# A change to a kernel

A Trainium2 kernel in raw Bass. Each change is traced through the code before it is run; then its result is given, and at the end why.

## The inputs

From the reference program:

~~~python
kernel_name = 'mk_adj_ffn_d1_adj_r2_6eced2'
~~~

The reference program's inputs, by name, type and shape:

~~~text
x: float32 [2048, 512]
adj: float32 [2048, 2048]
L0_ffn_shared_w1: float32 [1024, 512]
L0_ffn_shared_w2: float32 [512, 1024]
L0_ffn_expert_w1: float32 [8, 1024, 512]
L0_ffn_expert_w2: float32 [8, 512, 1024]
L0_ffn_router_w: float32 [8, 512]
L0_ffn_ln_gamma: float32 [512]
L0_ffn_ln_beta: float32 [512]
~~~

## The kernel

This version passes the check below. Parts that the changes do not touch are left out, as marked.

~~~python
from contextlib import ExitStack
import concourse.bass as bass
from concourse import mybir
ALU = mybir.AluOpType
ACT = mybir.ActivationFunctionType
F32 = mybir.dt.float32
F16 = mybir.dt.float16
BF16 = mybir.dt.bfloat16
I32 = mybir.dt.int32
I16 = mybir.dt.int16
AX_X = mybir.AxisListType.X
ds = bass.ds
P = 128
N = 2048
D = 512
F = 1024
E = 8
UNITS = E + 1
NT = N // P
DB = D // P
FB = F // P
EPS = 1e-5
QMIN = 1e-5
Z_GROUPS = [(0, 8, (0, 1, 2, 3, 4, 5, 6, 7)), (8, 4, (0, 1, 2, 3)), (12, 4, (0, 1, 4, 5))]
Y_GROUPS = [(0, 6), (6, 6), (12, 4)]
G0_COLS = Z_GROUPS[0][1] * P
REST = N - G0_COLS
UNROLL = 4
A_SCALE = 256.0
U_SCALE = 16.0
CHUNK = 1024
CHUNKS = UNITS * F * D // (P * CHUNK)
ROUNDS = 4
ROUND_STEPS = 2 * NT // ROUNDS
EARLY = 6
EARLY_W1 = 2
EARLY0 = CHUNKS - ROUNDS * EARLY
MACROS = 12
STEPS = len(Y_GROUPS) * NT // MACROS
IDLE = 8
MIXED = 4
ROUTED_TILES = N // P + E - 1
TILES = NT + ROUTED_TILES
BASE_W = D + 1
RING = 6
AHEAD = RING - 1
PAD = N
ROUTE_TILE = 12
def build(nc, x, adj, adj_t, w1, w2, router_t, gamma, beta, out):
    with ExitStack() as ctx:
        def sb(name, shape, dt):
            return ctx.enter_context(nc.sbuf_tensor(name, shape, dt))
        def sem(name):
            return ctx.enter_context(nc.semaphore(name))
        x1_dram = nc.dram_tensor("x1_scratch", [N, D], F32, kind="Internal").ap()
        h_dram = nc.dram_tensor("h_scratch", [N + P, 2 * D], F16, kind="Internal").ap()
        base_dram = nc.dram_tensor("base_scratch", [N + P, BASE_W], F32, kind="Internal").ap()
        s2_dram = nc.dram_tensor("s2_scratch", [UNITS, D], F32, kind="Internal").ap()
# ... lines 59 to 62 left out
        HALF = REST // 2
# ... lines 64 to 66 left out
        a_in = region[:, o:o + 4 * 2 * N].bitcast(F32).rearrange("p (b n) -> p b n", b=4); o += 8 * N
        t_in = region[:, o:o + 2 * 2 * N].bitcast(F32).rearrange("p (b n) -> p b n", b=2)
# ... lines 69 to 71 left out
        xhat = zreg[:, :].bitcast(F32).rearrange("p (t d) -> p t d", t=NT)
# ... lines 73 to 79 left out
        HL = Y_GROUPS[0][1] * P
# ... lines 81 to 93 left out
        SLOTS = 4
# ... lines 95 to 98 left out
        part = [work[:, 0:2 * HALF], work[:, 2 * HALF:4 * HALF], hb[:, 0, :], hb[:, 1, :]]
        part = [v.rearrange("p (h n) -> p h n", h=2) for v in part]
# ... lines 101 to 107 left out
        mv4 = sb("mv4", [P, UNROLL, 2], F32)
        r4 = sb("r4", [P, 4, UNROLL], F32)
# ... lines 110 to 113 left out
        power = sb("power", [P, UNROLL], F32)
# ... lines 115 to 126 left out
        def late(shape, dt=F32):
            n = 1
            for v in shape:
                n *= v
            words = n if dt != F16 else n // 2
            v = zf[:, taken[0]:taken[0] + words]
            taken[0] += words
            v = v.bitcast(dt) if dt != F32 else v
            return v.rearrange("p (a b) -> p a b", a=shape[0]) if len(shape) == 2 else v
# ... lines 136 to 163 left out
        before = sb("before", [P, E, E], F32)
        unit = sb("unit", [1, TILES], I32)
        bank = [ctx.enter_context(nc.psum_tensor(f"bank{i}", [P, 512], F32)) for i in range(8)]
# ... lines 167 to 175 left out
        x_in = [sem("x_in0"), sem("x_in1")]
        small_in = sem("small_in")
        a_loaded = [sem(f"a_loaded{i}") for i in range(4)]
        t_loaded = [sem(f"t_loaded{i}") for i in range(2)]
# ... lines 180 to 182 left out
        xh_seq = sem("xh_seq")
        xab_ok = sem("xab_ok")
        nm_ok = sem("nm_ok")
        xv_ok = sem("xv_ok")
        xr_ok = sem("xr_ok")
        xc_ok = sem("xc_ok")
        xn_ok = sem("xn_ok")
        sum_ok = sem("sum_ok")
        rest_ok = sem("rest_ok")
        shi_ok = sem("shi_ok")
        slo_ok = sem("slo_ok")
        deg_seq = sem("deg_seq")
        deg_ok = sem("deg_ok")
        deg_root = sem("deg_root")
        dinv_ok = sem("dinv_ok")
        uhi_ok = sem("uhi_ok")
# ... lines 199 to 270 left out
        adj_j = adj.rearrange("(j p) n -> j p n", p=P)
        adjt_j = adj_t.rearrange("(j p) n -> j p n", p=P)
        x_t = x.rearrange("(t p) d -> p t d", p=P)
# ... lines 274 to 276 left out
        XOPS = 2 * UNROLL
        LN_OPS = 3
        WOPS = 3
        EARLY_CHUNKS = ROUNDS * EARLY + 2 * EARLY_W1
        SHARED_CHUNKS = EARLY_CHUNKS + 4 * STEPS
        S2_FROM = (CHUNKS - 32, 0, 0)
        def slot_count(n, b):
            return (n - b) * 8
        def early_count(rnd):
            return EARLY if rnd < 2 else EARLY + EARLY_W1
        def early(rnd, s):
            if isinstance(rnd, int) and rnd < 2:
                return EARLY * rnd + s, 2, EARLY0 + EARLY * rnd + s
            q = 2 * EARLY + (EARLY + EARLY_W1) * (rnd - 2) + s
            return (q, 1, EARLY_W1 * (rnd - 2) + s) if s < EARLY_W1 else (q, 2, EARLY0 + EARLY * rnd + s - EARLY_W1)
        def early_at(q):
            rnd = 0
            while q >= early_count(rnd):
                q -= early_count(rnd)
                rnd += 1
            return early(rnd, q)
        def by_dma(q):
            return isinstance(q, int) and q < EARLY_CHUNKS and q % 2 == 1
        def turn_count(q):
            return q // 2 + 1 if isinstance(q, int) and q < EARLY_CHUNKS else q + 1 - EARLY_CHUNKS // 2
        def turn_bank(q, b):
            return q // 2 % 2 if isinstance(q, int) and q < EARLY_CHUNKS else b
        def later(g, m, s):
            q = EARLY_CHUNKS + STEPS * m + s
            if s == STEPS - 1:
                return q, 2, m
            if isinstance(m, int) and m == MIXED and s == STEPS - 2:
                return q, 2, EARLY0 - 1
            before = m <= MIXED if isinstance(m, int) else g == 0
            return q, 1, (2 * EARLY_W1 if before else 2 * EARLY_W1 - 1) + (STEPS - 1) * m + s
        block = ctx.enter_context(nc.Block())
        @block.sync
        def _(sp):
            def load_a(j, s, first):
                if not first:
                    sp.wait_ge(slo_ok, j - 3)
                sp.dma_start(a_in[:, s, :], adj_j[ds(j, 1), :, :].rearrange("a p n -> (a p) n")).then_inc(a_loaded[s], 16)
                if not (first and s < 2):
                    sp.wait_ge(rest_ok, j - 1)
                sp.dma_start(t_in[:, s % 2, :], adjt_j[ds(j, 1), :, :].rearrange("a p n -> (a p) n")
                             ).then_inc(t_loaded[s % 2], 16)
            load_a(0, 0, True)
            sp.dma_start(xhat[:, 0:UNROLL, :], x_t[:, 0:UNROLL, :]).then_inc(x_in[0], 16)
            def load_x(batch):
                sp.dma_start(xhat[:, ds(UNROLL * batch, UNROLL), :], x_t[:, ds(UNROLL * batch, UNROLL), :]
                             ).then_inc(x_in[1], 16)
            load_a(1, 1, True)
            load_x(1)
            for s in range(2, UNROLL):
                load_a(s, s, True)
            with sp.Fori(1, NT // UNROLL - 1) as i:
                for s in range(UNROLL):
                    load_a(UNROLL * i + s, s, False)
                    if s == 0:
                        load_x(i + 1)
            for s in range(UNROLL):
                load_a(NT - UNROLL + s, s, False)
            sp.dma_start(gb[:, 0, :], gamma.rearrange("(a d) -> a d", a=1).to_broadcast([P, D])).then_inc(small_in, 16)
            sp.dma_start(gb[:, 1, :], beta.rearrange("(a d) -> a d", a=1).to_broadcast([P, D])).then_inc(small_in, 16)
            sp.dma_start(rt[:, :, :], router_t.rearrange("(b p) e -> p b e", p=P)).then_inc(small_in, 16)
            def turn(q):
                q, kind, c = early_at(q)
                dst = (w1t if kind == 1 else w2t)[:, ds(c * CHUNK, CHUNK)]
                sp.wait_ge(tern_ok, q + 1)
                sp.dma_start(dst.bitcast(I16).rearrange("p (k r) -> p k r", r=P), steps16[:, q % 2, :], transpose=True
                             ).then_inc(turned, 16)
            def load_early(rnd, s):
                q, kind, c = early(rnd, s)
                if q >= 3:
                    sp.wait_ge(tern_ok, q - 2)
                    if by_dma(q - 3):
                        turn(q - 3)
                if kind == 1:
                    sp.dma_start(raw_early[q % 3].rearrange("p (a d) -> p a d", a=2),
                                 w1_c[c, :, :, :]).then_inc(early_loaded[q % 3], 16)
                else:
                    sp.dma_start(raw_early[q % 3], w2_c[c, :, :]).then_inc(early_loaded[q % 3], 16)
            def load_w(chunk, b):
                q, kind, c = chunk
                sp.wait_ge(tern_ok, q - 1)
                if kind == 1:
                    sp.dma_start(raw[:, b, :].rearrange("p (a d) -> p a d", a=2),
                                 w1_c[ds(c, 1), :, :, :].rearrange("c p b d -> (c p) b d")).then_inc(raw_loaded[b], 16)
                else:
                    sp.dma_start(raw[:, b, :], w2_c[ds(c, 1), :, :].rearrange("c p f -> (c p) f")
                                 ).then_inc(raw_loaded[b], 16)
# ... lines 368 to 370 left out
            def macro(g, m, first):
# ... lines 372 to 385 left out
                if g == 0:
                    if first:
                        sp.wait_ge(z_acc, 3)
                    sp.dma_start(xg_r[:, ds(3 * m, 3), :], x_t[:, ds(3 * m, 3), :]).then_inc(xg_in, 16)
            sp.wait_ge(z_acc, 1)
            def columns_of(n):
                return ht[n % RING].rearrange("p (k t) -> p k t", t=P)
            def load_shared(n):
                if n >= RING:
                    sp.wait_ge(m1_ok, n - RING + 1)
                    sp.wait_ge(r_ok, n - RING + 1)
                elif n >= 4:
                    sp.wait_ge(tr_ok, 2 * CHUNKS - EARLY_CHUNKS // 2)
                else:
                    sp.wait_ge(p2_step, 2 * NT + 2 * n + 2)
                sp.wait_ge(h_stored[n % 2], 16 * (n // 2) + 16)
                sp.dma_start(columns_of(n), h_dram[n * P:(n + 1) * P, :], transpose=True).then_inc(ht_in[n % RING], 16)
            def load_routed(n):
                sp.wait_ge(hrow_got[n % SLOTS], 16 * ((n - NT) // SLOTS) + 16)
                sp.wait_ge(m1_ok, n - RING + 1)
                sp.dma_start(columns_of(n), hslot[n % SLOTS], transpose=True).then_inc(ht_in[n % RING], 16)
# ... lines 407 to 434 left out
            def load_scale(n, b):
                u = sp.value_load(unit[0:1, ds(n, 1)], min_val=0, max_val=UNITS - 1)
                sp.wait_ge(y_ok, n - 1)
                sp.dma_start(s2bc[:, b, :], s2_dram[ds(u, 1), :].to_broadcast([P, D])).then_inc(s2_in[b], 16)
# ... lines 439 to 446 left out
        def _(pool):
            def pool_wait(s, value):
                pool.wait_ge(s, value)
                pool.sem_inc(pool_waits, 1)
            nc.gpsimd.memset(ident[:], 0.0).then_inc(const0, 1)
            nc.gpsimd.memset(ident2[:], 0.0).then_inc(const0, 1)
            nc.gpsimd.memset(ones[:], 1.0).then_inc(const0, 1)
            nc.gpsimd.memset(before[:, :, :], 1.0).then_inc(const0, 1)
            nc.gpsimd.memset(s2[:, :], 0.0).then_inc(const0, 1)
            pool.wait_ge(const0, 5)
            nc.gpsimd.affine_select(out=ident[:], in_=ident[:], compare_op=ALU.not_equal, fill=1.0, base=0,
                                    pattern=[[-1, P]], channel_multiplier=1).then_inc(consts, 1)
            nc.gpsimd.affine_select(out=ident2[:], in_=ident2[:], compare_op=ALU.not_equal, fill=2.0 * A_SCALE,
                                    base=0, pattern=[[-1, P]], channel_multiplier=1).then_inc(consts, 1)
            nc.gpsimd.affine_select(out=tri[:], in_=ones[:], compare_op=ALU.is_gt, fill=0.0, base=0,
                                    pattern=[[1, P]], channel_multiplier=-1).then_inc(consts, 1)
            nc.gpsimd.memset(unit[:, 0:NT], 0).then_inc(consts, 1)
            nc.gpsimd.memset(power[:, :], -0.5).then_inc(consts, 1)
            nc.gpsimd.affine_select(out=before[:, :, :], in_=before[:, :, :], compare_op=ALU.is_gt, fill=0.0, base=0,
                                    pattern=[[1, E], [-1, E]], channel_multiplier=0).then_inc(consts, 1)
            nc.gpsimd.iota(first_of[:, :], pattern=[[-1, E]], base=E, channel_multiplier=0,
                           allow_small_or_imprecise_dtypes=True).then_inc(consts, 1)
            pool.wait_ge(consts, 7)
            def x_root(batch):
                pool.wait_ge(xv_ok, batch + 1)
                nc.gpsimd.tensor_tensor(r4[:, 1, :], r4[:, 0, :], power[:, :], ALU.pow).then_inc(xr_ok, 1)
            def degree_root(j, b):
                pool.wait_ge(deg_ok, j + 1)
                nc.gpsimd.tensor_tensor(dv[:, b, 3:4], dv[:, b, 2:3], power[:, 0:1], ALU.pow).then_inc(deg_root, 1)
            degree_root(0, 0)
            x_root(0)
            with pool.Fori(0, NT // UNROLL - 1) as i:
                for s in range(UNROLL):
                    degree_root(UNROLL * i + s + 1, (s + 1) % 2)
                x_root(i + 1)
            for s in range(UNROLL - 1):
                degree_root(NT - UNROLL + s + 1, (s + 1) % 2)
            def norm_pair(t, alone=False):
                for r in range(2):
                    pool.wait_ge(ln_var, t + r + 1)
                    nc.gpsimd.tensor_tensor(rb[:, :, 1], rb[:, :, 0], power[:, 0:2], ALU.pow).then_inc(ln_root, 1)
                for b in range(2):
                    pool.wait_ge(ln_normed, t + b + 1)
                    nc.gpsimd.tensor_tensor(xb[:, b, :], xb[:, b, :], gb[:, 0, :], ALU.mult).then_inc(h_seq, 1)
                    pool.wait_ge(h_seq, t + b + 1)
                    nc.gpsimd.tensor_tensor(xb[:, b, :], xb[:, b, :], gb[:, 1, :], ALU.add).then_inc(h_ok, 1)
                for b in range(2):
                    if alone:
                        pool.wait_ge(h_ok, t + b + 1)
                        pool.wait_ge(h_stored[b], slot_count(t + b, b))
                        nc.gpsimd.tensor_copy(hb[:, b, 0:D], xb[:, b, :]).then_inc(hhi_ok, 1)
                    pool.wait_ge(hhi_ok, t + b + 1)
                    nc.gpsimd.tensor_tensor(hb[:, b, D:2 * D], xb[:, b, :], hb[:, b, 0:D],
                                            ALU.subtract).then_inc(hlo_ok, 1)
                for b in range(2):
                    pool_wait(hlo_ok, t + b + 1)
                    pool.dma_start(h_dram[ds((t + b) * P, P), :], hb[:, b, :]).then_inc(h_stored[b], 16)
            pool.wait_ge(small_in, 48)
            with pool.Fori(0, Y_GROUPS[2][0] // 2) as i:
                norm_pair(2 * i)
            norm_pair(12, True)
            norm_pair(14, True)
            pool.wait_ge(hlo_ok, NT)
            for b in range(2):
                pool.wait_ge(h_stored[b], 16 * NT // 2)
            nc.gpsimd.memset(zero_row, 0.0).then_inc(zero_ok, 1)
            pool.wait_ge(zero_ok, 1)
            pool.dma_start(h_dram[N:N + P, :], zero_row[:, 0:D].bitcast(F16)).then_inc(pads_stored, 16)
            pool.dma_start(base_dram[N:N + P, :], zero_row).then_inc(pads_stored, 16)
            nc.gpsimd.iota(tile_no, pattern=[[1, ROUTED_TILES]], base=0, channel_multiplier=0,
                           allow_small_or_imprecise_dtypes=True).then_inc(route_consts, 1)
            nc.gpsimd.iota(tok_pad, pattern=[[P, NT]], base=-PAD, channel_multiplier=1,
                           allow_small_or_imprecise_dtypes=True).then_inc(route_consts, 1)
            pool.wait_ge(tr_ok, 2 * CHUNKS - EARLY_CHUNKS // 2)
            nc.gpsimd.iota(lane_no, pattern=[[1, P], [0, NT]], base=0, channel_multiplier=0,
                           allow_small_or_imprecise_dtypes=True).then_inc(route_consts, 1)
            pool.wait_ge(pads_stored, 32)
            pool.wait_ge(lst_ok, 1)
            def tokens(n):
                return bass.IndirectOffsetOnAxis(ap=lst[:, n - NT:n - NT + 1], axis=0)
            def gather_h(n):
                if n >= NT + SLOTS:
                    pool_wait(ht_in[(n - SLOTS) % RING], 16 * ((n - SLOTS) // RING) + 16)
                pool.indirect_dma_start(out=hslot[n % SLOTS], out_offset=None, in_=h_dram,
                                        in_offset=tokens(n)).then_inc(hrow_got[n % SLOTS], 16)
            def gather_base(n):
                pool.indirect_dma_start(out=base_t[:, n % 2, :], out_offset=None, in_=base_dram,
                                        in_offset=tokens(n)).then_inc(base_got[n % 2], 16)
            def scatter(n):
                pool_wait(y_ok, n + 1)
                pool.indirect_dma_start(out=out, out_offset=tokens(n), in_=o_t[:, n % 2, :], in_offset=None,
                                        bounds_check=N - 1, oob_is_err=False).then_inc(out_stored[n % 2], 16)
            for n in range(NT, NT + SLOTS):
                gather_h(n)
            pool.wait_ge(gate_stored, 16)
            for b in range(2):
                pool_wait(y_stored[b], 16 * NT // 2)
# ... lines 544 to 552 left out
            for b in range(2):
                pool.wait_ge(out_stored[b], 16 * ((ROUTED_TILES + 1 - b) // 2))
        @block.scalar
        def _(act):
            def high_s(j, b, first):
                act.wait_ge(sum_ok, j + 1)
                if not first:
                    act.wait_ge(p1_step, j - 1)
                    act.wait_ge(slo_ok, j - 1)
                nc.scalar.activation(hl_z[:, b % 2, 0, :], a_in[:, b, 0:G0_COLS], ACT.Copy, scale=A_SCALE).then_inc(shi_ok, 1)
            def high_u(i, s):
                j = UNROLL * i + s
                xj = xhat[:, ds(j, 1), :].rearrange("p a d -> p (a d)")
                act.wait_ge(xc_ok, i + 1)
                nc.scalar.activation(xj, xj, ACT.Identity, bias=r4[:, 3, s:s + 1], scale=r4[:, 2, s:s + 1]).then_inc(xn_ok, 1)
                act.wait_ge(dinv_ok, j + 1)
                act.wait_ge(xn_ok, j + 1)
                nc.scalar.activation(u_hi[:, ds(j * D, D)], xj, ACT.Copy, scale=dinv[:, ds(j, 1)]).then_inc(uhi_ok, 1)
            def x_moment(batch, k):
                s = k % UNROLL
                n = 2 * UNROLL * (batch - 1) + k
                if k == 0:
                    act.wait_ge(x_in[1], 16 * batch)
                if not (isinstance(batch, int) and batch == 1 and k == 0):
                    act.wait_ge(xab_ok, n)
                xt = xhat[:, ds(UNROLL * batch + s, 1), :].rearrange("p a d -> p (a d)")
                if k < UNROLL:
                    nc.scalar.activation(junk[:, :], xt, ACT.Copy, accum_out=xsum[:, 0, s:s + 1]).then_inc(xab_ok, 1)
                else:
                    act.wait_ge(nm_ok, batch + 1)
                    nc.scalar.activation(junk[:, :], xt, ACT.Square, bias=mv4[:, s, 0:1],
                                         accum_out=xsum[:, 1, s:s + 1]).then_inc(xab_ok, 1)
            BEFORE = {3: (6, 7)}
            AFTER = {0: (0, 1, 2), 1: (3,), 2: (4, 5)}
            def stream_round(i, last):
                for s in range(UNROLL):
                    if not last:
                        for k in BEFORE.get(s, ()):
                            x_moment(i + 1, k)
                    high_s(UNROLL * i + s, s, isinstance(i, int) and i == 0 and s < 2)
                    high_u(i, s)
                    if not last:
                        for k in AFTER.get(s, ()):
                            x_moment(i + 1, k)
            for i in range(NT // UNROLL):
                stream_round(i, i == NT // UNROLL - 1)
            def part_high(k):
                if k < 2:
                    act.wait_ge(rest_ok, NT)
                    act.wait_ge(p1_step, NT - 1)
                elif k >= 4:
                    act.wait_ge(rest_step, k - 3)
                nc.scalar.activation(part[k % 4][:, 0, :], kept[:, k // NT, k % NT, :], ACT.Copy,
                                     scale=A_SCALE).then_inc(parthi_ok, 1)
            def z_high(g):
                t0, count, banks = Z_GROUPS[g]
                act.wait_ge(z_acc, g + 1)
                for k in range(count):
                    nc.scalar.activation(z_hi[:, t0 + k, :], acc[banks[k]], ACT.Copy,
                                         scale=dinvz[:, t0 + k:t0 + k + 1]).then_inc(zhi_ok, 1)
            def sums(chunk, b, src, first=False):
                q, kind, c = chunk
                if not first:
                    act.wait_ge(tern_ok, q - 1)
                for a in range(2):
                    if not (isinstance(q, int) and q == 0 and a == 0):
                        act.wait_ge(abs_ok, 2 * q + a)
                    nc.scalar.activation(junk[:, :], src[:, a * D:(a + 1) * D], ACT.Abs,
                                         accum_out=asum[:, b, a:a + 1]).then_inc(abs_ok, 1)
            def store_w(chunk, b):
                q, kind, c = chunk
                dst = (w1t if kind == 1 else w2t)[:, ds(c * CHUNK, CHUNK)]
                if by_dma(q):
                    act.wait_ge(turned, 16 * (q // 2) + 16)
                    nc.scalar.activation(dst, dst.bitcast(I16), ACT.Sign).then_inc(wt_ok, 1)
                    return
                act.wait_ge(tr_ok, turn_count(q))
                nc.scalar.activation(dst, pst16[turn_bank(q, b)], ACT.Sign).then_inc(wt_ok, 1)
# ... lines 631 to 634 left out
            LAG = 3
# ... lines 636 to 690 left out
            def h_high(t, b):
                act.wait_ge(h_ok, t + 1)
                if not (isinstance(t, int) and t < 2):
                    act.wait_ge(h_stored[b], slot_count(t, b))
                nc.scalar.activation(hb[:, b, 0:D], xb[:, b, :], ACT.Copy).then_inc(hhi_ok, 1)
            def store_x1(g, xg):
                t0, count = Y_GROUPS[g]
                for k in range(0, count, 2):
                    act.wait_ge(x1_ok, t0 + k + 2)
                    act.dma_start(x1_t[:, t0 + k:t0 + k + 2, :], xg[:, k:k + 2, :]).then_inc(x1_stored, 16)
            s2_rows = s2_dram.rearrange("u (c k r) -> k (u c) r", k=4, r=32)
            def store_s2(part, c0, c1, base):
                act.wait_ge(s2t_ok, part + 1)
                for k in range(4):
                    act.dma_start(s2_rows[k, c0:c1, :], s2t[32 * k + c0 - base:32 * k + c1 - base, :]
                                  ).then_inc(s2_stored[part], 16)
            store_w(early(ROUNDS - 1, early_count(ROUNDS - 1) - LAG), (EARLY_CHUNKS - LAG) % 2)
            act.wait_ge(rest_step, 2 * NT - 2)
# ... lines 709 to 731 left out
            def tile(n, b, lead):
                for half in range(2):
                    act.wait_ge(pre_ok, 2 * n + half + 1)
                    if lead >= 1:
                        act.wait_ge(h1lo_ok, 2 * n + half - 1)
                    cols = slice(half * 512, half * 512 + 512)
                    nc.scalar.activation(h1[:, cols], pre[:, cols], ACT.Silu).then_inc(h1_ok, 1)
                    if lead >= 2:
                        act.wait_ge(m2_ok, n - 1)
                    if lead == 1:
                        act.wait_ge(ln_seq, 5 * 12 + 6)
                        act.wait_ge(x1_stored, 16 * NT // 2)
                    act.wait_ge(h1_ok, 2 * n + half + 1)
                    nc.scalar.activation(h1hl[:, b, 0, cols], h1[:, cols], ACT.Copy, scale=U_SCALE).then_inc(h1hi_ok, 1)
            def shared_store(n, b):
                act.wait_ge(y_ok, n + 1)
                act.dma_start(base_dram[ds(n * P, P), 0:D], base_t[:, b, 0:D]).then_inc(y_stored[b], 16)
            def store_gate():
                act.wait_ge(gate_ok, 1)
                act.dma_start(base_dram[0:N, D:D + 1].rearrange("(t p) a -> p (t a)", p=P), gate,
                              allow_slow_non_contiguous=True).then_inc(gate_stored, 16)
            def next_base(n, b):
                act.wait_ge(y_stored[b], 8 * (n - b))
                act.dma_start(base_t[:, b, 0:D], x1_t[:, ds(n, 1), :].rearrange("p a d -> p (a d)")
                              ).then_inc(base_in[b], 16)
            def shared_tile(n, r):
                tile(n, r % 2, min(n, 2) if isinstance(n, int) else 2)
                if not (isinstance(n, int) and n < 2):
                    next_base(n, r % 2)
                if not (isinstance(n, int) and n == 0):
                    shared_store(n - 1, (r + 1) % 2)
# ... lines 763 to 782 left out
        def _(dve):
            def chained(ins, s, value):
                ins.then_inc(s, 1)
                dve.wait_ge(s, value)
            dve.wait_ge(consts, 7)
            def x_stats(batch, s):
                t = UNROLL * batch + s
                chained(nc.vector.bn_stats(st4[:, s, :], xhat[:, ds(t, 1), :].rearrange("p a d -> p (a d)")),
                        xh_seq, XOPS * batch + 2 * s + 1)
                dve.sem_inc(dve_waits, 1)
                nc.vector.bn_aggr(mv4[:, s, :], st4[:, s, :]).then_inc(xh_seq, 1)
            def x_first():
                dve.wait_ge(xh_seq, XOPS)
                nc.vector.tensor_scalar(r4[:, 0, :], mv4[:, :, 1], EPS, None, ALU.add).then_inc(xv_ok, 1)
                chained(nc.vector.tensor_scalar(mv4[:, :, 0], mv4[:, :, 0], -1.0, None, ALU.mult), nm_ok, 1)
            def x_mean(batch):
                dve.wait_ge(xab_ok, 2 * UNROLL * batch - UNROLL)
                nc.vector.tensor_scalar(mv4[:, :, 0], xsum[:, 0, :], -1.0 / D, None, ALU.mult).then_inc(nm_ok, 1)
            def x_var(batch):
                dve.wait_ge(xab_ok, 2 * UNROLL * batch)
                nc.vector.tensor_scalar(r4[:, 0, :], xsum[:, 1, :], 1.0 / D, EPS, ALU.mult, ALU.add).then_inc(xv_ok, 1)
            def x_scales(batch, first):
                dve.wait_ge(xr_ok, batch + 1)
                if not first:
                    dve.wait_ge(nm_ok, batch + 1)
                    dve.wait_ge(xn_ok, UNROLL * batch)
                nc.vector.tensor_scalar(r4[:, 2, :], r4[:, 1, :], U_SCALE, None, ALU.mult)
                nc.vector.scalar_tensor_tensor(out=r4[:, 3, :], in0=mv4[:, :, 0], scalar=U_SCALE, in1=r4[:, 1, :],
                                               op0=ALU.mult, op1=ALU.mult).then_inc(xc_ok, 1)
            def sums_of(j, s):
                b = s % 2
                dve.wait_ge(a_loaded[s], 4 * (j - s) + 16)
                dve.wait_ge(t_loaded[b], 8 * (j - b) + 16)
                nc.vector.scalar_tensor_tensor(out=a_in[:, s, 0:G0_COLS], in0=a_in[:, s, 0:G0_COLS], scalar=1.0,
                                               in1=t_in[:, b, 0:G0_COLS], op0=ALU.mult, op1=ALU.add,
                                               accum_out=rs[:, b, 0:1]).then_inc(sum_ok, 1)
                halves = lambda v: v.rearrange("p (g n) -> p g n", g=2)
                nc.vector.scalar_tensor_tensor(out=kept[:, :, ds(j, 1), :].rearrange("p g j n -> p g (j n)"),
                                               in0=halves(a_in[:, s, G0_COLS:N]), scalar=1.0,
                                               in1=halves(t_in[:, b, G0_COLS:N]), op0=ALU.mult, op1=ALU.add,
                                               accum_out=rs[:, b, 1:2]).then_inc(rest_ok, 1)
                deg, safe = dv[:, b, 1:2], dv[:, b, 2:3]
                dve.wait_ge(sum_ok, j + 1)
                dve.wait_ge(rest_ok, j + 1)
                chained(nc.vector.tensor_scalar(deg, rs[:, b, 0:1], rs[:, b, 1:2], 0.5, ALU.add, ALU.mult), deg_seq, j + 1)
                nc.vector.tensor_scalar(safe, deg, 1.0, 1e-30, ALU.add, ALU.max).then_inc(deg_ok, 1)
            def dinv_of(j, b):
                deg, root = dv[:, b, 1:2], dv[:, b, 3:4]
                dve.wait_ge(deg_root, j + 1)
                nc.vector.scalar_tensor_tensor(out=dinv[:, ds(j, 1)], in0=deg, scalar=-1.0, in1=root,
                                               op0=ALU.is_gt, op1=ALU.mult).then_inc(dinv_ok, 1)
            def lows(j, s):
                b = s % 2
                dve.wait_ge(shi_ok, j + 1)
                nc.vector.scalar_tensor_tensor(out=hl_z[:, b, 1, :], in0=a_in[:, s, 0:G0_COLS], scalar=A_SCALE,
                                               in1=hl_z[:, b, 0, :], op0=ALU.mult, op1=ALU.subtract).then_inc(slo_ok, 1)
                xj = xhat[:, ds(j, 1), :].rearrange("p a d -> p (a d)")
                dve.wait_ge(uhi_ok, j + 1)
                nc.vector.scalar_tensor_tensor(out=u_lo[:, ds(j * D, D)], in0=xj, scalar=dinv[:, ds(j, 1)],
                                               in1=u_hi[:, ds(j * D, D)], op0=ALU.mult,
                                               op1=ALU.subtract).then_inc(ulo_ok, 1)
            def stream_round(i, last):
                for s in range(UNROLL):
                    j = UNROLL * i + s
                    more = s < UNROLL - 1 or not last
                    first = isinstance(i, int) and i == 0 and s == 0
                    if first:
                        lows(j, s)
                    if more:
                        sums_of(j + 1, (s + 1) % UNROLL)
                    if not last and s == 2:
                        x_mean(i + 1)
                    if not last and s == 3:
                        x_var(i + 1)
                    if not first:
                        lows(j, s)
                    if more:
                        dinv_of(j + 1, (s + 1) % 2)
                if not last:
                    x_scales(i + 1, False)
            sums_of(0, 0)
            dve.wait_ge(x_in[0], 16)
            for s in range(UNROLL):
                x_stats(0, s)
            x_first()
            dinv_of(0, 0)
            x_scales(0, True)
            stream_round(0, False)
            with dve.Fori(1, NT // UNROLL - 1) as i:
                stream_round(i, False)
            stream_round(NT // UNROLL - 1, True)
            dve.wait_ge(dinv_ok, NT)
            nc.vector.tensor_scalar(dinvz[:, :], dinv[:, :], 0.5 / A_SCALE, None, ALU.mult).then_inc(dinvz_ok, 1)
            def part_low(k):
                dve.wait_ge(parthi_ok, k + 1)
                nc.vector.scalar_tensor_tensor(out=part[k % 4][:, 1, :], in0=kept[:, k // NT, k % NT, :],
                                               scalar=A_SCALE, in1=part[k % 4][:, 0, :], op0=ALU.mult,
                                               op1=ALU.subtract).then_inc(partlo_ok, 1)
            def z_low(g):
                t0, count, banks = Z_GROUPS[g]
                dve.wait_ge(z_acc, g + 1)
                for k in range(count):
                    dve.wait_ge(zhi_ok, t0 + k + 1)
                    nc.vector.scalar_tensor_tensor(out=z_lo[:, t0 + k, :], in0=acc[banks[k]],
                                                   scalar=dinvz[:, t0 + k:t0 + k + 1], in1=z_hi[:, t0 + k, :],
                                                   op0=ALU.mult, op1=ALU.subtract).then_inc(zlo_ok, 1)
            def ternary(chunk, b, src, first=False):
                q, kind, c = chunk
# ... lines 891 to 894 left out
                else:
                    k, width, scale, total = 1, F, s2[:, ds(c, 1)], thr[:, b, 1, 1:2]
                    nc.vector.tensor_scalar(total, asum[:, b, 0:1], asum[:, b, 1:2], None, ALU.add).then_inc(w_seq, 1)
                    n += 1
                    dve.wait_ge(w_seq, base + n)
                nc.vector.tensor_scalar(scale, total, 1.0 / width, QMIN, ALU.mult, ALU.max)
                nc.vector.tensor_scalar(thr[:, b, 0, 0:k], total, 1.0 / width, QMIN, ALU.mult, ALU.max).then_inc(w_seq, 1)
                n += 1
                dve.wait_ge(w_seq, base + n)
# ... lines 904 to 923 left out
            def early_round(rnd):
                for s in range(ROUND_STEPS):
                    k = ROUND_STEPS * rnd + s + 2
                    if k < 2 * NT:
                        part_low(k)
                    if s < early_count(rnd):
                        q = early(rnd, s)[0]
                        ternary(early(rnd, s), q % 2, raw_early[q % 3], q < 2)
# ... lines 932 to 938 left out
            early_round(3)
            def turn_s2(part, done):
                dve.wait_ge(tern_ok, done)
                if part:
                    dve.wait_ge(s2_stored[part - 1], 64)
                nc.vector.transpose(s2t[:, :], s2[:, S2_FROM[part]:S2_FROM[part] + 32]).then_inc(s2t_ok, 1)
            def norm_parts(part, t):
                if isinstance(t, int) and t >= 12:
                    x1 = [xg_z[:, t - 12 + b, :] for b in range(2)]
# ... lines 948 to 953 left out
                if part:
                    src = [xb[:, b, :] for b in range(2)]
                    dve.wait_ge(ln_root, t + part)
                    for b in range(2):
                        nc.vector.tensor_scalar(src[b], x1[b] if part == 1 else src[b], mvb[:, b, 0:1], rb[:, b, 1:2],
                                                ALU.subtract, ALU.mult).then_inc(ln_seq if part == 1 else ln_normed, 1)
                if part == 2:
                    return
# ... lines 962 to 970 left out
                dve.wait_ge(ln_seq, n + 4)
                nc.vector.tensor_scalar(rb[:, :, 0], mvb[:, :, 1], EPS, None, ALU.add).then_inc(ln_var, 1)
            def low(g, J, b):
                nc_ = Y_GROUPS[g][1] * P
                src, dst = at[:, b, 0:nc_], hl[:, b, :, 0:nc_]
                if g == 2:
                    src, dst = at_end[:, (J - 2 * NT) % 3, :], hl_end[:, (J - 2 * NT) % 3, :, :]
                dve.wait_ge(athi_ok, J + 1)
                nc.vector.scalar_tensor_tensor(out=dst[:, 1, :], in0=src, scalar=A_SCALE, in1=dst[:, 0, :],
                                               op0=ALU.mult, op1=ALU.subtract).then_inc(atlo_ok, 1)
            NORM_STEPS = {0: (), 1: (0, 1, 2), 2: (0, 2, 3)}
            def macro(g, m, norm_t=None, x1_from=None):
                for s in range(STEPS):
                    b = s % 2
                    if not (isinstance(m, int) and m == 0 and s < 2) and (s != 1 or x1_from is None):
                        low(g, STEPS * m + s, b)
                    if s == 0 and x1_from is not None:
                        x1_of_group(g - 1, x1_from)
                        low(g, STEPS * m + 1, 1)
                    if not (isinstance(m, int) and m == IDLE):
                        ternary(later(g, m - (g == 2), s), b, raw[:, b, :])
                    if norm_t is not None and s in NORM_STEPS[g]:
                        norm_parts(NORM_STEPS[g].index(s), norm_t)
            def x1_of_group(g, xg):
                t0, count = Y_GROUPS[g]
                x_rows = xg if g < 2 else raw[:, :, :].rearrange("p b (t d) -> p (b t) d", d=D)
                if g < 2:
                    dve.wait_ge(xg_in, 16 * Y_GROUPS[2][0] // 3)
                dve.wait_ge(p2_step, NT * (g + 1))
                for k in range(count):
                    if g == 2 and k % 2 == 0:
                        dve.wait_ge(xz_in[k // 2], 16)
                    nc.vector.scalar_tensor_tensor(out=xg[:, k, :], in0=acc[k], scalar=1.0 / (A_SCALE * U_SCALE),
                                                   in1=x_rows[:, k, :], op0=ALU.mult, op1=ALU.add).then_inc(x1_ok, 1)
            r_n = [0]
            def rstep(ins):
                r_n[0] += 1
                chained(ins, r_seq, r_n[0])
# ... lines 1009 to 1030 left out
            LO = 2
            def tile(n, b, shared, lead, u, between=()):
                for half in range(2):
                    dve.wait_ge(m1_ok, n + 1)
                    if lead >= 1:
                        dve.wait_ge(h1_ok, 2 * n + half - 1)
                    nc.vector.tensor_tensor(
                        pre[:, half * 512:(half + 1) * 512].rearrange("p (f t) -> p f t", f=4),
# ... lines 1039 to 1049 left out
            def route(n):
                row = lambda v: v[:, ds(n, 1), :].rearrange("p a e -> p (a e)")
                dve.wait_ge(r_ok, n + 1)
                chained(nc.vector.tensor_reduce(row(lg), ps_r[:, 0:3 * E].rearrange("p (a e) -> p e a", e=E),
                                                AX_X, ALU.add), l_seq, LO * n + 1)
                chained(nc.vector.tensor_reduce(mx[:, ds(n, 1)], row(lg), AX_X, ALU.max), l_seq, LO * n + 2)
                nc.vector.scalar_tensor_tensor(out=row(key), in0=row(lg), scalar=mx[:, ds(n, 1)], in1=first_of[:, :],
                                               op0=ALU.is_equal, op1=ALU.mult).then_inc(l_ok, 1)
# ... lines 1058 to 1076 left out
            def shared_tile(n, r, routes=(), between=()):
                lead = min(n, 2) if isinstance(n, int) else 2
                tile(n, r % 2, True, lead, 0, between)
                if not (isinstance(n, int) and n == 0):
                    output(n - 1, (r + 1) % 2, True, min(n - 1, 2) if isinstance(n, int) else 2)
                for t in routes:
                    route(t)
# ... lines 1084 to 1097 left out
            def rs_(ins):
                q[0] += 1
                chained(ins, rt_seq, q[0])
# ... lines 1101 to 1124 left out
            def mark_lanes():
                dve.wait_ge(route_consts, 3)
                nc.vector.tensor_tensor(lane_hot, lane_no, rr[:, 0:1, :].to_broadcast([P, P, NT]),
                                        ALU.is_equal).then_inc(slots_ok, 1)
# ... lines 1129 to 1142 left out
            def list_of_tokens():
                dve.wait_ge(list_ok, 1)
                nc.vector.tensor_scalar(lst, ps_list, float(PAD), None, ALU.add).then_inc(lst_ok, 1)
# ... lines 1146 to 1149 left out
            def load_unit(n):
                return dve.value_load(unit[0:1, ds(n, 1)], min_val=0, max_val=UNITS - 1)
# ... lines 1152 to 1169 left out
            def parts(dst, a_hi, a_lo, b_hi, b_lo, start):
                nc.tensor.matmul(dst, a_hi, b_hi, start=start, stop=False, skip_group_check=True)
                nc.tensor.matmul(dst, a_hi, b_lo, start=False, stop=False, skip_group_check=True)
                return nc.tensor.matmul(dst, a_lo, b_hi, start=False, stop=False, skip_group_check=True)
            def block_j(j, s, start):
                pe.wait_ge(ulo_ok, j + 1)
                for k in range(Z_GROUPS[0][1]):
                    c = slice(k * P, (k + 1) * P)
                    last = parts(acc[k], hl_z[:, s % 2, 0, c], hl_z[:, s % 2, 1, c], u_hi[:, ds(j * D, D)],
                                 u_lo[:, ds(j * D, D)], start)
                last.then_inc(p1_step, 1)
            pe.wait_ge(consts, 7)
            def add_identity(g, u, start, tiles=None, left=()):
                t0, count, banks = Z_GROUPS[g]
                for k in tiles or range(count):
                    t = t0 + k
                    if k < len(left):
                        pe.wait_ge(zlo_ok, left[k])
                    last = nc.tensor.matmul(acc[banks[k]], ident2[:, :], u[:, t * D:(t + 1) * D], start=start,
                                            stop=False, skip_group_check=True)
                return last
# ... lines 1191 to 1273 left out
            def columns_in(n):
                pe.wait_ge(ht_in[n % RING], 16 * (n // RING) + 16)
# ... lines 1276 to 1289 left out
            def logits(n):
                columns_in(n)
                if n:
                    pe.wait_ge(l_ok, n)
                for d in range(DB):
                    for h in range(2):
                        c = (h * DB + d) * P
                        last = nc.tensor.matmul(ps_r[:, 0:3 * E], ht[n % RING][:, c:c + P],
                                                r3[:, d, :, :].rearrange("p a e -> p (a e)"),
                                                start=(d == 0 and h == 0), stop=False, skip_group_check=True)
                last.then_inc(r_ok, 1)
# ... lines 1301 to 1315 left out
            def load_unit(n):
                return pe.value_load(unit[0:1, n:n + 1], min_val=0, max_val=UNITS - 1)
# ... lines 1318 to 1367 left out
def kernel(x, adj, L0_ffn_shared_w1, L0_ffn_shared_w2, L0_ffn_expert_w1, L0_ffn_expert_w2, L0_ffn_router_w,
# ... lines 1369 to 1383 left out
    args = [nc.dram_tensor(f"in_{k}", v.shape, mybir.dt.from_np(v.dtype), kind="ExternalInput").ap()
            for k, v in arrays.items()]
    out = nc.dram_tensor("out", (N, D), F32, kind="ExternalOutput").ap()
# ... lines 1387 to 1390 left out
~~~

## The check

Each version is built for the chip and then run in the instruction-level simulator with its race detector on. The run must end, and the outputs must be finite and agree with the reference within bounds. A version can fail by a data race, a semaphore race, a deadlock, NaN or inf, wrong values, a read of memory that it has not written, or a refusal by the build. The simulator fills memory that was never written with NaN and refuses most reads of bytes that still belong to an earlier tile.

## Change 1, to the kernel above

~~~diff
--- before.py
+++ after.py
@@ -189,6 +189,8 @@
         xn_ok = sem("xn_ok")
         sum_ok = sem("sum_ok")
         rest_ok = sem("rest_ok")
+        first_half = sem("first_half")
+        first_rest = sem("first_rest")
         shi_ok = sem("shi_ok")
         slo_ok = sem("slo_ok")
         deg_seq = sem("deg_seq")
@@ -320,15 +322,19 @@
                     sp.wait_ge(rest_ok, j - 1)
                 sp.dma_start(t_in[:, s % 2, :], adjt_j[ds(j, 1), :, :].rearrange("a p n -> (a p) n")
                              ).then_inc(t_loaded[s % 2], 16)
-            load_a(0, 0, True)
-            sp.dma_start(xhat[:, 0:UNROLL, :], x_t[:, 0:UNROLL, :]).then_inc(x_in[0], 16)
+            for c in (slice(0, G0_COLS), slice(G0_COLS, N)):
+                half = first_half if c.start == 0 else first_rest
+                sp.dma_start(a_in[:, 0, c], adj_j[0, :, c]).then_inc(half, 16)
+                sp.dma_start(t_in[:, 0, c], adjt_j[0, :, c]).then_inc(half, 16)
+            sp.dma_start(xhat[:, 0:1, :], x_t[:, 0:1, :]).then_inc(x_in[0], 16)
             def load_x(batch):
                 sp.dma_start(xhat[:, ds(UNROLL * batch, UNROLL), :], x_t[:, ds(UNROLL * batch, UNROLL), :]
                              ).then_inc(x_in[1], 16)
             load_a(1, 1, True)
+            sp.dma_start(xhat[:, 1:UNROLL, :], x_t[:, 1:UNROLL, :]).then_inc(x_in[0], 16)
+            load_a(2, 2, True)
             load_x(1)
-            for s in range(2, UNROLL):
-                load_a(s, s, True)
+            load_a(3, 3, True)
             with sp.Fori(1, NT // UNROLL - 1) as i:
                 for s in range(UNROLL):
                     load_a(UNROLL * i + s, s, False)
@@ -468,13 +474,17 @@
                            allow_small_or_imprecise_dtypes=True).then_inc(consts, 1)
             pool.wait_ge(consts, 7)
             def x_root(batch):
-                pool.wait_ge(xv_ok, batch + 1)
+                pool.wait_ge(xv_ok, batch + 2)
                 nc.gpsimd.tensor_tensor(r4[:, 1, :], r4[:, 0, :], power[:, :], ALU.pow).then_inc(xr_ok, 1)
+            def x_first_root(part, c):
+                pool.wait_ge(xv_ok, part + 1)
+                nc.gpsimd.tensor_tensor(r4[:, 1, c], r4[:, 0, c], power[:, c], ALU.pow).then_inc(xr_ok, 1)
             def degree_root(j, b):
                 pool.wait_ge(deg_ok, j + 1)
                 nc.gpsimd.tensor_tensor(dv[:, b, 3:4], dv[:, b, 2:3], power[:, 0:1], ALU.pow).then_inc(deg_root, 1)
             degree_root(0, 0)
-            x_root(0)
+            x_first_root(0, slice(0, 1))
+            x_first_root(1, slice(1, UNROLL))
             with pool.Fori(0, NT // UNROLL - 1) as i:
                 for s in range(UNROLL):
                     degree_root(UNROLL * i + s + 1, (s + 1) % 2)
@@ -563,7 +573,7 @@
             def high_u(i, s):
                 j = UNROLL * i + s
                 xj = xhat[:, ds(j, 1), :].rearrange("p a d -> p (a d)")
-                act.wait_ge(xc_ok, i + 1)
+                act.wait_ge(xc_ok, 1 if j == 0 else i + 2)
                 nc.scalar.activation(xj, xj, ACT.Identity, bias=r4[:, 3, s:s + 1], scale=r4[:, 2, s:s + 1]).then_inc(xn_ok, 1)
                 act.wait_ge(dinv_ok, j + 1)
                 act.wait_ge(xn_ok, j + 1)
@@ -579,11 +589,12 @@
                 if k < UNROLL:
                     nc.scalar.activation(junk[:, :], xt, ACT.Copy, accum_out=xsum[:, 0, s:s + 1]).then_inc(xab_ok, 1)
                 else:
-                    act.wait_ge(nm_ok, batch + 1)
+                    act.wait_ge(nm_ok, batch + 2)
                     nc.scalar.activation(junk[:, :], xt, ACT.Square, bias=mv4[:, s, 0:1],
                                          accum_out=xsum[:, 1, s:s + 1]).then_inc(xab_ok, 1)
             BEFORE = {3: (6, 7)}
             AFTER = {0: (0, 1, 2), 1: (3,), 2: (4, 5)}
+            AFTER_FIRST = {1: (0, 1), 2: (2, 3, 4, 5)}
             def stream_round(i, last):
                 for s in range(UNROLL):
                     if not last:
@@ -592,7 +603,7 @@
                     high_s(UNROLL * i + s, s, isinstance(i, int) and i == 0 and s < 2)
                     high_u(i, s)
                     if not last:
-                        for k in AFTER.get(s, ()):
+                        for k in (AFTER if i else AFTER_FIRST).get(s, ()):
                             x_moment(i + 1, k)
             for i in range(NT // UNROLL):
                 stream_round(i, i == NT // UNROLL - 1)
@@ -791,31 +802,41 @@
                         xh_seq, XOPS * batch + 2 * s + 1)
                 dve.sem_inc(dve_waits, 1)
                 nc.vector.bn_aggr(mv4[:, s, :], st4[:, s, :]).then_inc(xh_seq, 1)
-            def x_first():
-                dve.wait_ge(xh_seq, XOPS)
-                nc.vector.tensor_scalar(r4[:, 0, :], mv4[:, :, 1], EPS, None, ALU.add).then_inc(xv_ok, 1)
-                chained(nc.vector.tensor_scalar(mv4[:, :, 0], mv4[:, :, 0], -1.0, None, ALU.mult), nm_ok, 1)
+            def x_first(part, c):
+                dve.wait_ge(xh_seq, 2 * c.stop)
+                nc.vector.tensor_scalar(r4[:, 0, c], mv4[:, c, 1], EPS, None, ALU.add).then_inc(xv_ok, 1)
+                chained(nc.vector.tensor_scalar(mv4[:, c, 0], mv4[:, c, 0], -1.0, None, ALU.mult), nm_ok, part + 1)
+            def x_first_scales(part, c):
+                dve.wait_ge(xr_ok, part + 1)
+                nc.vector.tensor_scalar(r4[:, 2, c], r4[:, 1, c], U_SCALE, None, ALU.mult)
+                nc.vector.scalar_tensor_tensor(out=r4[:, 3, c], in0=mv4[:, c, 0], scalar=U_SCALE, in1=r4[:, 1, c],
+                                               op0=ALU.mult, op1=ALU.mult).then_inc(xc_ok, 1)
             def x_mean(batch):
                 dve.wait_ge(xab_ok, 2 * UNROLL * batch - UNROLL)
                 nc.vector.tensor_scalar(mv4[:, :, 0], xsum[:, 0, :], -1.0 / D, None, ALU.mult).then_inc(nm_ok, 1)
             def x_var(batch):
                 dve.wait_ge(xab_ok, 2 * UNROLL * batch)
                 nc.vector.tensor_scalar(r4[:, 0, :], xsum[:, 1, :], 1.0 / D, EPS, ALU.mult, ALU.add).then_inc(xv_ok, 1)
-            def x_scales(batch, first):
-                dve.wait_ge(xr_ok, batch + 1)
-                if not first:
-                    dve.wait_ge(nm_ok, batch + 1)
-                    dve.wait_ge(xn_ok, UNROLL * batch)
+            def x_scales(batch):
+                dve.wait_ge(xr_ok, batch + 2)
+                dve.wait_ge(nm_ok, batch + 2)
+                dve.wait_ge(xn_ok, UNROLL * batch)
                 nc.vector.tensor_scalar(r4[:, 2, :], r4[:, 1, :], U_SCALE, None, ALU.mult)
                 nc.vector.scalar_tensor_tensor(out=r4[:, 3, :], in0=mv4[:, :, 0], scalar=U_SCALE, in1=r4[:, 1, :],
                                                op0=ALU.mult, op1=ALU.mult).then_inc(xc_ok, 1)
             def sums_of(j, s):
                 b = s % 2
-                dve.wait_ge(a_loaded[s], 4 * (j - s) + 16)
-                dve.wait_ge(t_loaded[b], 8 * (j - b) + 16)
+                opening = isinstance(j, int) and j == 0
+                if opening:
+                    dve.wait_ge(first_half, 32)
+                else:
+                    dve.wait_ge(a_loaded[s], 4 * (j - s) + (16 if s else 0))
+                    dve.wait_ge(t_loaded[b], 8 * (j - b) + (16 if b else 0))
                 nc.vector.scalar_tensor_tensor(out=a_in[:, s, 0:G0_COLS], in0=a_in[:, s, 0:G0_COLS], scalar=1.0,
                                                in1=t_in[:, b, 0:G0_COLS], op0=ALU.mult, op1=ALU.add,
                                                accum_out=rs[:, b, 0:1]).then_inc(sum_ok, 1)
+                if opening:
+                    dve.wait_ge(first_rest, 32)
                 halves = lambda v: v.rearrange("p (g n) -> p g n", g=2)
                 nc.vector.scalar_tensor_tensor(out=kept[:, :, ds(j, 1), :].rearrange("p g j n -> p g (j n)"),
                                                in0=halves(a_in[:, s, G0_COLS:N]), scalar=1.0,
@@ -831,43 +852,60 @@
                 dve.wait_ge(deg_root, j + 1)
                 nc.vector.scalar_tensor_tensor(out=dinv[:, ds(j, 1)], in0=deg, scalar=-1.0, in1=root,
                                                op0=ALU.is_gt, op1=ALU.mult).then_inc(dinv_ok, 1)
-            def lows(j, s):
+            def low_s(j, s):
                 b = s % 2
                 dve.wait_ge(shi_ok, j + 1)
                 nc.vector.scalar_tensor_tensor(out=hl_z[:, b, 1, :], in0=a_in[:, s, 0:G0_COLS], scalar=A_SCALE,
                                                in1=hl_z[:, b, 0, :], op0=ALU.mult, op1=ALU.subtract).then_inc(slo_ok, 1)
+            def low_u(j):
                 xj = xhat[:, ds(j, 1), :].rearrange("p a d -> p (a d)")
                 dve.wait_ge(uhi_ok, j + 1)
                 nc.vector.scalar_tensor_tensor(out=u_lo[:, ds(j * D, D)], in0=xj, scalar=dinv[:, ds(j, 1)],
                                                in1=u_hi[:, ds(j * D, D)], op0=ALU.mult,
                                                op1=ALU.subtract).then_inc(ulo_ok, 1)
+            def stream_step(i, s, last):
+                j = UNROLL * i + s
+                more = s < UNROLL - 1 or not last
+                if more:
+                    sums_of(j + 1, (s + 1) % UNROLL)
+                if not last and s == 2:
+                    x_mean(i + 1)
+                if not last and s == 3:
+                    x_var(i + 1)
+                low_s(j, s)
+                low_u(j)
+                if more:
+                    dinv_of(j + 1, (s + 1) % 2)
             def stream_round(i, last):
                 for s in range(UNROLL):
-                    j = UNROLL * i + s
-                    more = s < UNROLL - 1 or not last
-                    first = isinstance(i, int) and i == 0 and s == 0
-                    if first:
-                        lows(j, s)
-                    if more:
-                        sums_of(j + 1, (s + 1) % UNROLL)
-                    if not last and s == 2:
-                        x_mean(i + 1)
-                    if not last and s == 3:
-                        x_var(i + 1)
-                    if not first:
-                        lows(j, s)
-                    if more:
-                        dinv_of(j + 1, (s + 1) % 2)
+                    stream_step(i, s, last)
                 if not last:
-                    x_scales(i + 1, False)
+                    x_scales(i + 1)
+            one, others = slice(0, 1), slice(1, UNROLL)
             sums_of(0, 0)
             dve.wait_ge(x_in[0], 16)
-            for s in range(UNROLL):
+            x_stats(0, 0)
+            x_first(0, one)
+            low_s(0, 0)
+            dinv_of(0, 0)
+            x_first_scales(0, one)
+            dve.wait_ge(x_in[0], 32)
+            x_stats(0, 1)
+            low_u(0)
+            for s in range(2, UNROLL):
                 x_stats(0, s)
-            x_first()
-            dinv_of(0, 0)
-            x_scales(0, True)
-            stream_round(0, False)
+            x_first(1, others)
+            sums_of(1, 1)
+            x_first_scales(1, others)
+            for s in range(1, UNROLL - 1):
+                low_s(s, s)
+                dinv_of(s, s % 2)
+                low_u(s)
+                sums_of(s + 1, s + 1)
+            x_mean(1)
+            dinv_of(UNROLL - 1, 1)
+            stream_step(0, UNROLL - 1, False)
+            x_scales(1)
             with dve.Fori(1, NT // UNROLL - 1) as i:
                 stream_round(i, False)
             stream_round(NT // UNROLL - 1, True)
~~~

### Trace

1. Hunks in order.
 - Semaphores `first_half` and `first_rest` are new.
 - SP: tile 0 of `a_in`/`t_in` loads as two column halves. `xhat` rows 0 and 1:4 load by two DMAs, both on `x_in[0]`. `load_x(1)` moves between `load_a(2)` and `load_a(3)`.
 - Pool: `x_root` waits `batch + 2`, and `x_first_root` takes columns 0 and 1:4 of `r4`.
 - ACT: thresholds on `xc_ok` and `nm_ok` rise by one, and `AFTER_FIRST` delays the moments of round 0.
 - DVE: `x_first` and its scales are split in two. `x_scales`, the `sums_of` waits, `low_s`/`low_u` and the prologue order change.

2. Do the `a_loaded`/`t_loaded` counts hold? Tile 0 no longer increments `a_loaded[0]` or `t_loaded[0]`. For `a_loaded[0]`, j=4 waits 4*4+0=16, its first DMA; j=8 waits 32; j=12 waits 48. For `t_loaded[0]`, j=2 waits 16 and j=4 waits 32. For slot 1, j=1 waits 16 and j=3 waits 8*2+16=32. All agree.

3. Is the first tile complete when read? `dve.wait_ge(first_half, 32)` needs the full total of its two DMAs, and `first_rest` 32 does the same. The second-half DMAs write columns G0_COLS:N while the first sum touches 0:G0_COLS, so they are disjoint. The 2-D slices `[P, 1024]` match on both sides.

4. Slot reuse: `load_a(4)` rewrites `a_in[0]` after `slo_ok` ≥ 1. `low_s(0, 0)` follows both sums of tile 0 on DVE and waits `shi_ok` ≥ 1, so ACT has also read it. `t_in[0]` for j=4 waits `rest_ok` ≥ 3, meaning `sums_of(2)` is done. For j=5, `slo_ok` ≥ 2 follows `sums_of(1)`. These close.

5. DVE bookkeeping: `x_stats(0,0)` raises `xh_seq` to 1 and 2; `x_first(0, one)` waits 2*1=2. `x_stats(0,1)` chains at 3, and after s=3 the value is 8, which is what `x_first(1, others)` waits. `nm_ok` goes 1, 2, then `x_mean(1)` makes 3; `x_moment` waits batch+2=3. `xv_ok` goes 1, 2, 3 against `x_root(1)` at 3. `xc_ok` goes 1, 2, 3; `high_u` waits 1 for j=0, 2 for j=1..3, 3 for round 1. Round 3 waits 5, reached by `x_scales(3)`.

6. Could the prologue deadlock?
 - Pool does degree_root(0), x_first_root(0), x_first_root(1), degree_root(1..4), x_root(1). DVE supplies deg 1, xv 1, xv 2, deg 2, and so on to deg 5 from `sums_of(4, 0)`, then xv 3: the same order.
 - ACT's `high_u(0)` needs xc 1 and dinv 1, both before `low_u(0)`. `high_s(1)` needs `sum_ok` 2, before `low_s(1)`.
 - `high_u(1)` needs dinv 2, given before `low_u(1)`. The middle step s=2 repeats this with dinv 3.
 - `x_mean(1)` waits `xab_ok` 4. ACT runs k=0,1 after tile 1 and k=2,3 after tile 2, and only k=4 needs `nm_ok` 3.
 - `dinv_of(3)` precedes `stream_step(0, 3)`. `x_var(1)` waits `xab_ok` 8; k=6,7 precede `high_s(3)` on ACT. `sums_of(4)` needs slo 1 and rest 3, both past. No cycle.

7. Is PE still protected? `block_j` waits only `ulo_ok`. `low_s(j)` precedes `low_u(j)` for j=0, 1, 2 and in `stream_step`, and those wait `shi_ok` and `uhi_ok`. `high_s(2)` waits `p1_step` ≥ 1 and `slo_ok` ≥ 1 before reusing `hl_z[0]`; `low_s(2)` inherits this through `shi_ok` 3.

8. Do small tiles collide? ACT reads column 0 of `r4[:, 3]` and `r4[:, 2]` while DVE writes columns 1:4, at different addresses. `dv[:, 1]` is rewritten by `sums_of(3)` after `dinv_of(1)`, and `dv[:, 0]` by `sums_of(2)` after `dinv_of(0)`. `mv4[:, c, 0]` is chained through `nm_ok` before its scale read. `x_mean(1)` overwrites it after `x_first_scales(1, others)`, which its wait on `xab_ok` 4 covers through ACT's wait on `xc_ok` 2. Pool's `pow` operands are SBUF tensors, which it may access.

9. Which increments can meet `dve.wait_ge(x_in[0], 16)`? SP issues `xhat[:, 0:1, :]` with +16 on `x_in[0]`. It then runs `load_a(1, 1, True)`, whose two waits are both skipped (`not first` is false; `first and s < 2` is true). Next it issues `xhat[:, 1:UNROLL, :]` with +16 on the same semaphore. No SP wait separates them, so both are in flight together. The Trainium skill (DMA: Bandwidth & Descriptors) says up to 16 engines each post +1 independently, and that two in-flight DMAs sharing one semaphore can fill an intermediate threshold with the later one's early completions. Value 16 can thus be, say, 12 from row 0 and 4 from rows 1:4. `x_stats(0, 0)` then reads row 0 with partitions not landed.

10. Does anything else order row 0? Just before it, DVE passes `first_half` and `first_rest` at 32, but those count other DMAs; completion in issue order on a queue is not given. The later `wait_ge(x_in[0], 32)` is a full total and sound, but it comes after the read. Nothing closes the question in step 9.

11. Does `x_in[1]` already show that such sharing is tolerated? `load_x(2)` comes after `slo_ok` ≥ 1 and `rest_ok` ≥ 3, while ACT waits `x_in[1]` ≥ 16 for batch 1; neither directly orders the other. In the likely timing ACT's wait is passed before `rest_ok` reaches 3, because in the new order `sums_of(2)` follows `low_u(1)`, which needs `uhi_ok` 2. That pair is loose in form but not issued back to back. On `x_in[0]` both DMAs are certainly outstanding together. The original gave batches 0 and 1, which also overlapped, separate semaphores. A detector that takes one queue's increments as ordered would still let this through, and that leaves real doubt.

12. Weighing: counts, slot reuse and progress close. The fault found is the threshold of 16 on `x_in[0]` with two unordered DMAs adding to it, met at the very start. The forecast is a semaphore race, with a pass possible if same-queue increments are treated as ordered.

Verdict before the run: it fails with a semaphore race (chance of passing: 32 in 100).

### Result

The version failed with a semaphore race.

~~~text
SemaphoreRace: DVE (I-2907) waits for semaphore $100 x_in0 >= 16, which can be met by SP (I-56) (incremented it to 16) and also by SP (I-59) (incremented it to 32): on hardware the wait may pass after either.
~~~

## Trying a fix

Step 9 found this: SP's I-56 (row 0) and I-59 (rows 1:4) raise `x_in0` to 16 and 32, both able to meet I-2907's wait for 16. Rows 1:4 need their own semaphore. Step 11's `x_in[1]` overlap gets an SP wait between batches.

~~~diff
--- before.py
+++ after.py
@@ -174,5 +174,5 @@
         ps_cnt = bank[7][:, CNT0:CNT0 + (NT + 1) * E].rearrange("p (t e) -> p t e", e=E)
         ps_list = bank[7][:, LIST0:LIST0 + ROUTED_TILES]
-        x_in = [sem("x_in0"), sem("x_in1")]
+        x_in = [sem("x_in0"), sem("x_in1"), sem("x_in2")]
         small_in = sem("small_in")
         a_loaded = [sem(f"a_loaded{i}") for i in range(4)]
@@ -332,5 +332,5 @@
                              ).then_inc(x_in[1], 16)
             load_a(1, 1, True)
-            sp.dma_start(xhat[:, 1:UNROLL, :], x_t[:, 1:UNROLL, :]).then_inc(x_in[0], 16)
+            sp.dma_start(xhat[:, 1:UNROLL, :], x_t[:, 1:UNROLL, :]).then_inc(x_in[2], 16)
             load_a(2, 2, True)
             load_x(1)
@@ -340,4 +340,5 @@
                     load_a(UNROLL * i + s, s, False)
                     if s == 0:
+                        sp.wait_ge(x_in[1], 16 * i)
                         load_x(i + 1)
             for s in range(UNROLL):
@@ -890,5 +891,5 @@
             dinv_of(0, 0)
             x_first_scales(0, one)
-            dve.wait_ge(x_in[0], 32)
+            dve.wait_ge(x_in[2], 16)
             x_stats(0, 1)
             low_u(0)
~~~

Each part of the first batch now has one DMA, one semaphore and a full wait for 16. Before `load_x(i + 1)`, SP waits for 16 * i, exactly the total already issued on `x_in[1]`, so the next increment follows those counted and no cycle arises. One more semaphore should fit. The remaining doubt is a fault in the reordered prologue or in left-out lines, though the printed counts of the other semaphores close. Chance of passing: 86 in 100.

The patched version passed the check.

The run confirms that the patched version passes; it was not run on a chip. The patch cures the fault: each part of the first batch has one DMA, one semaphore and a full wait. SP's wait for `16 * i` on `x_in[1]` went in by the same try, so no run shows it was needed. It gives up issuing `load_x(i + 1)`, and what follows it on SP, before the earlier batch has landed. Issuing it after `load_a` of `s == 1` would also order it after ACT's wait.

## Why change 1 failed

The rule that decides the case: where a wait counts a DMA's increment, another increment that it did not count is safe only when it is ordered after the wait or after the increments that the wait counted. The load of rows 1:4 was ordered after neither.

The Trainium skill's DMA page gives the physical cause: the engines finish independently, and a later DMA's early completions can fill the count of an earlier one. A chip could therefore be harmed: `bn_stats` may read partitions of row 0 that have not landed (not run).

Before the change one DMA loaded `xhat[:, 0:UNROLL, :]`, so the printed lines gave `x_in[0]` a single increment.

The trace in hindsight. Step 9 decided it, and step 10 rightly rules out the other waits.

Steps 9 and 11 overstate: "so both are in flight together" and "certainly outstanding together". The code only fails to order the two, so overlap is possible, not certain. The result settles the doubt in step 11 whether issue from one queue is enough: both reported increments are SP's.

Step 11's second suspicion, `x_in[1]`, was not reported. In the failing version `load_x(2)` follows `rest_ok` 3, which needs only `uhi_ok` 2, while ACT's wait at 16 comes after its activation for tile 1 raises `uhi_ok` to 2. So the step's "likely timing" orders nothing. Step 6 says that only k=4 needs `nm_ok` 3; in the code every k from 4 to 7 waits for it, which does not change the step's conclusion. The patched version makes SP wait for 16 on `x_in[1]` before `load_x(2)`, which puts that increment after the one ACT counts. No run isolates that edit.

To carry over. When one DMA is split in two on the same semaphore, check that the second DMA is ordered after every wait at the first partial total, or after the increments of the first DMA. If neither holds, the total of 16 may mix completions of both, even when both are issued from one queue.
